# A change to a kernel

A Trainium2 kernel in raw Bass. Each change is traced through the code before it is run; then its result is given, and at the end why.

## The inputs

From the reference program:

~~~python
kernel_name = 'mk_gnn_preln_d4_gnn_r64_5a35c5'
~~~

The reference program's inputs, by name, type and shape:

~~~text
x: float32 [10000, 512]
src: int32 [5000]
dst: int32 [5000]
edge_attr_128: float32 [5000, 128]
edge_type_8: int32 [5000]
edge_weight: float32 [5000]
L0_gnn_W1: float32 [640, 1280]
L0_gnn_b1: float32 [1280]
L0_gnn_W2: float32 [1280, 1280]
L0_gnn_b2: float32 [1280]
L0_gnn_W3: float32 [1792, 640]
L0_gnn_b3: float32 [640]
L0_gnn_W4: float32 [640, 512]
L0_gnn_b4: float32 [512]
L1_gnn_W: float32 [512, 512]
L1_gnn_a_src: float32 [8, 64]
L1_gnn_a_dst: float32 [8, 64]
L1_gnn_et_emb: float32 [8, 8]
L1_gnn_ln_gamma: float32 [512]
L1_gnn_ln_beta: float32 [512]
L2_gnn_W: float32 [512, 512]
L2_gnn_b: float32 [512]
L3_gnn_W_gcn: float32 [512, 128]
L3_gnn_b_gcn: float32 [128]
L3_gnn_W_fc: float32 [512, 128]
L3_gnn_b_fc: float32 [512]
~~~

## The kernel

This version passes the check below. Parts that the changes do not touch are left out, as marked.

~~~python
import concourse.bass as bass
from concourse import mybir
from contextlib import ExitStack
F32 = mybir.dt.float32
F32R = mybir.dt.float32r
I32 = mybir.dt.int32
U32 = mybir.dt.uint32
U16 = mybir.dt.uint16
ALU = mybir.AluOpType
ACT = mybir.ActivationFunctionType
P = 128
NODES = 10000
EDGES = 5000
F = 512
FE = 128
IN = F + FE
HID = 2 * IN
KF = F // P
KI = IN // P
KH = HID // P
HEADS = 8
HD = F // HEADS
GW = F // 2
HALF = IN // 2
GROUP = 4
NEW = P - 1
ET = 40
EG = ET // GROUP
ER = EG // 2
NT = 80
NG = NT // GROUP
NR = NG // 2
# ... lines 33 to 38 stand in the diff
assert ET * NEW >= EDGES and NT * P >= NODES and (ET - 1) * NEW < EDGES
def group_rows(table, g, cols):
    return table[bass.ds(g * (GROUP * P), GROUP * P), 0:cols].rearrange("(j p) f -> p j f", p=P)
def tiles(x, width=F):
    return [x[:, i // GROUP, i % GROUP, 0:width] for i in range(2 * GROUP)]
def over(ap, shape):
    return ap.broadcast_to(shape)
def layer_norm_stats(dve, rows, st, steps, base, var_ready):
    for i, row in enumerate(rows):
        dve.bn_stats(st["raw"][:, i, :], row).then_inc(steps, 1)
    dve.wait_ge(steps, base + len(rows))
    dve.sem_inc(st["go"], 1)
    for i in range(len(rows)):
        dve.bn_aggr(st["mv"][:, i, :], st["raw"][:, i, :]).then_inc(var_ready, 1)
def layer_norm_std(act, st, eps):
    return act.activation(st["std"][:, :], st["mv"][:, :, 1], ACT.Sqrt, bias=eps[:, 0:1])
def layer_norm_scale(dve, st, steps, base, norm_ready, times=None):
    dve.reciprocal(st["rstd"][:, :], st["std"][:, :]).then_inc(steps, 1)
    dve.wait_ge(steps, base)
    if times is not None:
        dve.tensor_tensor(st["rstd"][:, :], st["rstd"][:, :], times, ALU.mult).then_inc(steps, 1)
        dve.wait_ge(steps, base + 1)
    dve.scalar_tensor_tensor(out=st["shift"][:, :], in0=st["mv"][:, :, 0], scalar=-1.0, in1=st["rstd"][:, :],
# ... lines 62 to 74 left out
    def sem(self, name):
        self.sems.append(self.nc.alloc_semaphore(name))
        return self.sems[-1]
# ... lines 78 to 87 left out
def split_on_act(act, raw, hi, loaded, count, hi_done):
    act.wait_ge(loaded, count)
# ... lines 90 to 93 left out
def three(pe, out, a, b, first, last):
# ... lines 95 to 97 left out
    return pe.matmul(out, al, bh, start=False, stop=last)
def prepare(nc, core, a, keep, l0):
    sem = core.sem
# ... lines 101 to 111 left out
    with ExitStack() as st:
# ... lines 113 to 117 left out
        last = sb("last", [P, ET])
# ... lines 119 to 146 left out
        def blocks(engine, body):
            with engine.Fori(0, KH // 2 - 1) as it:
# ... lines 149 to 152 left out
        with nc.Block() as block:
# ... lines 154 to 224 left out
            def _(dve):
# ... lines 226 to 241 left out
                step(dve.tensor_tensor(last[:, :], dst_i[:, :], nxt_i[:, :], ALU.not_equal))
                step(dve.tensor_tensor(val[:, :], last[:, :], slot_i[:, :], ALU.mult))
# ... lines 244 to 247 left out
                step(dve.tensor_tensor(val2[:, :], last[:, :], move[:, :], ALU.mult))
# ... lines 249 to 293 left out
                with dve.Fori(0, KH // 2 - 1) as it:
# ... lines 295 to 361 left out
def layer0_edges(nc, core, a, keep, l0, T0):
    sem = core.sem
    idx_staged, go = sem("b_idx"), sem("b_go")
    x_loaded = [sem("b_x0"), sem("b_x1")]
    attr_loaded = [sem("b_attr0"), sem("b_attr1")]
    dve_init = sem("b_init")
    ln_step, var_ready, std_ready, norm_ready, h_ready = (sem("b_" + n) for n in ("lnstep", "var", "std", "norm", "h"))
# ... lines 369 to 376 left out
    with ExitStack() as st:
# ... lines 378 to 397 left out
        with nc.Block() as block:
            @block.gpsimd
            def _(pool):
                with pool.Fori(0, ER + 1) as r:
# ... lines 402 to 405 left out
                    for i in range(2 * GROUP):
                        pool.indirect_dma_start(X[:, i // GROUP, i % GROUP, :], None, a["x"][:, :],
                                                bass.IndirectOffsetOnAxis(idx[:, i:i + 1], 0),
                                                bounds_check=NODES - 1, oob_is_err=False).then_inc(x_loaded[i // GROUP], 16)
                    pool.wait_ge(x_loaded[0], r * 64 + 64)
                    pool.wait_ge(x_loaded[1], r * 64 + 64)
                    pool.sem_inc(go, 1)
            @block.sync
            def _(sp):
                for b in range(2):
                    sp.dma_start(attr[:, b, :, :], a["attr_win"][:, b, :, :]).then_inc(attr_loaded[b], 16)
                with sp.Fori(0, ER) as r:
# ... lines 418 to 425 left out
                for b in range(2):
                    sp.wait_ge(attr_loaded[b], 16 * (ER + 1))
            @block.scalar
            def _(act):
# ... lines 430 to 437 left out
                def norm(r):
# ... lines 439 to 460 left out
                def edge_rows(r, t):
                    nr, nb, during, last = turn_plan(r, t)
# ... lines 463 to 474 left out
                    transposed(nr, nb, last)
                act.wait_ge(dve_init, 4)
                norm(0)
                transposed(0, 0, range(KI))
                with act.Fori(0, ER) as r:
# ... lines 480 to 495 left out
            def _(dve):
# ... lines 497 to 501 left out
                def norm(r):
                    dve.wait_ge(x_loaded[0], r * 64 + 64)
                    dve.wait_ge(x_loaded[1], r * 64 + 64)
# ... lines 505 to 530 left out
                def edge_rows(r, t):
                    nr, nb, during, last = turn_plan(r, t)
# ... lines 533 to 545 left out
                    transposed(nr, nb, last)
                norm(0)
                transposed(0, 0, range(KI))
                with dve.Fori(0, ER) as r:
# ... lines 550 to 554 left out
                    for m in range(KH):
# ... lines 556 to 559 left out
                        if m == 4:
                            norm(r + 1)
# ... lines 562 to 565 left out
            def _(pe):
# ... lines 567 to 588 left out
                def second(r, b, j):
                    t = 4 * b + j
                    nr, nb, during, last = turn_plan(r, t)
# ... lines 592 to 603 left out
                    transpose(nr, nb, last)
# ... lines 605 to 616 left out
                with pe.Fori(0, ER) as r:
# ... lines 618 to 629 left out
def layer0_nodes(nc, core, a, keep, T0, x1):
    sem = core.sem
    w3_loaded, w_loaded, w_hi, w_lo, init = sem("c_w3"), sem("c_w"), sem("c_whi"), sem("c_wlo"), sem("c_init")
    x_loaded = [sem("c_x0"), sem("c_x1")]
# ... lines 634 to 636 left out
    ln_step, var_ready, std_ready, norm_ready, h_ready = (sem("c_" + n) for n in ("lnstep", "var", "std", "norm", "h"))
# ... lines 638 to 642 left out
    GT = 2 * GROUP
    with ExitStack() as st:
# ... lines 645 to 662 left out
        with nc.Block() as block:
            @block.sync
            def _(sp):
                def load(g, b):
                    sp.dma_start(X[:, b, :, :], group_rows(a["x"], g, F)).then_inc(x_loaded[b], 16)
# ... lines 668 to 686 left out
                with sp.Fori(0, NR - 2) as r:
# ... lines 688 to 695 left out
                for r in (NR - 2, NR - 1):
                    sp.wait_ge(tp_ready, r * TPR + 2 * KF)
                    for b in range(2):
                        if r == NR - 1:
                            load(b, b)
                        elif b:
                            load_last(X, b, x_loaded)
# ... lines 703 to 712 left out
                for b in range(2):
                    sp.wait_ge(stored[b], 16 * NR)
                    sp.wait_ge(x_loaded[b], 16 * (NR + 1) + 32 * b)
            @block.gpsimd
            def _(pool):
# ... lines 718 to 721 left out
                def round_(r, late):
                    pool.tensor_copy(idx[:, :], keep["slot"][:, bass.ds(r * GT, GT)]).then_inc(idx_staged, 1)
                    pool.wait_ge(idx_staged, r + 1)
                    pool.wait_ge(u_out, r * (2 * GT) + 4)
                    pool.sem_inc(go, 1)
                    for i in range(GT):
                        pool.indirect_dma_start(G[:, i // GROUP, i % GROUP, :], None, T0[:, :],
                                                bass.IndirectOffsetOnAxis(idx[:, i:i + 1], 0),
                                                bounds_check=ROWS_E - 1, oob_is_err=False).then_inc(run_loaded[i // GROUP], 16)
                    for b in range(2):
                        pool.wait_ge(res_loaded[b], r * 16 + (16 + late * b))
                        pool.tensor_tensor(XB[:, b, :, :], XB[:, b, :, :], over(b4[:, :].unsqueeze(1), [P, GROUP, F]),
                                           ALU.add).then_inc(res_ready, 1)
                    for b in range(2):
                        pool.wait_ge(run_loaded[b], r * 64 + 64)
                    pool.sem_inc(go, 1)
                with pool.Fori(0, NR - 1) as r:
                    round_(r, 0)
                round_(NR - 1, 32)
            @block.scalar
            def _(act):
# ... lines 743 to 767 left out
                with act.Fori(0, NR) as r:
# ... lines 769 to 778 left out
            def _(dve):
                def stats(r, late, first):
                    if first % GROUP == 0:
                        b = first // GROUP
                        dve.wait_ge(x_loaded[b], r * 16 + (16 + late * b))
# ... lines 784 to 820 left out
                def round_(r, late):
                    for j in range(GROUP):
                        add_run(r, 0, j)
                    for j in range(GROUP):
                        add_run(r, 1, j)
                        hidden(r, 0, Z_SLOT[j])
                        stats(r + 1, late, 2 * j)
                    for j in range(GROUP):
                        if j == 0:
                            scale(r + 1)
                        add_residual(r, 0, j)
                        hidden(r, 1, Z_SLOT[j])
                    for j in range(GROUP):
                        add_residual(r, 1, j)
                        turned_rows(r + 1, (2 * j, 2 * j + 1))
# ... lines 836 to 841 left out
                with dve.Fori(0, NR - 2) as r:
                    round_(r, 0)
                for r in (NR - 2, NR - 1):
                    round_(r, 32)
            @block.tensor
            def _(pe):
# ... lines 848 to 889 left out
                with pe.Fori(0, NR) as r:
# ... lines 891 to 901 left out
def layer1_messages(nc, core, a, keep, x1, msg, logit):
    sem = core.sem
# ... lines 904 to 906 left out
    x_loaded = [sem("d_x0"), sem("d_x1")]
    ln_step, var_ready, std_ready, norm_ready, h_ready = (sem("d_" + n) for n in ("lnstep", "var", "std", "norm", "h"))
# ... lines 909 to 913 left out
    with ExitStack() as st:
# ... lines 915 to 931 left out
        with nc.Block() as block:
# ... lines 933 to 943 left out
            def _(pool):
                pool.memset(diag[:, :, :, :], 0.0).then_inc(diag_set, 1)
                def gather(g, b, before, turned):
                    pool.wait_ge(x_loaded[b], before)
# ... lines 948 to 954 left out
                    for i in range(2 * GROUP):
                        pool.indirect_dma_start(X[:, b, i // GROUP, i % GROUP, :], None, x1[:, :],
                                                bass.IndirectOffsetOnAxis(idx[:, b, i:i + 1], 0),
                                                bounds_check=ROWS_N - 1, oob_is_err=False).then_inc(x_loaded[b], 16)
# ... lines 959 to 961 left out
                with pool.Fori(0, ER) as r:
                    gather(r * 2 + 1, 1, r * 128, r * 16)
                    gather(r * 2 + 2, 0, r * 128 + 128, r * 16 + 8)
                pool.wait_ge(x_loaded[0], 128 * (ER + 1))
                pool.wait_ge(x_loaded[1], 128 * ER)
                pool.sem_inc(go, 1)
            @block.scalar
            def _(act):
# ... lines 970 to 998 left out
                with act.Fori(0, ER) as r:
# ... lines 1000 to 1021 left out
            def _(dve):
                def stats(b, q, loaded):
                    if q == 0:
                        dve.wait_ge(x_loaded[b], loaded)
# ... lines 1026 to 1067 left out
                with dve.Fori(0, ER) as r:
# ... lines 1069 to 1084 left out
            def _(pe):
# ... lines 1086 to 1117 left out
                with pe.Fori(0, ER) as r:
# ... lines 1119 to 1143 left out
def layer1_softmax(nc, core, a, keep, logit, match):
    sem = core.sem
    loaded, same_ready, turned, flat, fwd_done, bwd_done, shifted, exped, back, out_done = (
        sem("s_" + n) for n in ("loaded", "same", "turned", "flat", "fwd", "bwd", "shift", "exp", "back", "out"))
    built = sem("s_built")
    with ExitStack() as st:
# ... lines 1150 to 1157 left out
        with nc.Block() as block:
            @block.sync
            def _(sp):
                sp.dma_start(ids[:, :], a["dst_flat"].broadcast_to([HEADS, ROWS_E])).then_inc(loaded, 16)
# ... lines 1162 to 1181 left out
            def _(dve):
# ... lines 1183 to 1188 left out
                dve.wait_ge(loaded, 16)
# ... lines 1190 to 1199 left out
def layer1_sums(nc, core, a, keep, msg, prob, match, T1):
    sem = core.sem
# ... lines 1202 to 1206 left out
    with ExitStack() as st:
# ... lines 1208 to 1217 left out
        with nc.Block() as block:
            @block.sync
            def _(sp):
                with sp.Fori(0, EG) as g:
# ... lines 1222 to 1229 left out
            def _(act):
                with act.Fori(0, EG) as g:
# ... lines 1232 to 1237 left out
            def _(pool):
                pool.wait_ge(init, 1)
                with pool.Fori(0, EG) as g:
# ... lines 1241 to 1250 left out
            def _(dve):
# ... lines 1252 to 1271 left out
                def group(g, last):
                    for j in range(GROUP):
                        if j < GROUP - 2:
                            split(g, j + 2)
                        elif not last:
# ... lines 1277 to 1280 left out
                with dve.Fori(0, EG - 1) as g:
# ... lines 1282 to 1314 left out
def layer1_nodes(nc, core, a, keep, x1, T1, x2):
    sem = core.sem
    w_loaded, init, idx_staged, go = sem("n_w"), sem("n_init"), sem("n_idx"), sem("n_go")
    x_loaded = [sem("n_x0"), sem("n_x1")]
    run_loaded = [sem("n_g0"), sem("n_g1")]
    ln_step, var_ready, std_ready, norm_ready, h_ready = (sem("n_" + n) for n in ("lnstep", "var", "std", "norm", "h"))
    ln2_step, var2_ready, std2_ready, norm2_ready, n_ready = (sem("n2_" + n) for n in ("lnstep", "var", "std", "norm", "n"))
    res_ready, added, times_gamma, out_ready = sem("n_res"), sem("n_added"), sem("n_gamma"), sem("n_out")
    stored = sem("n_stored")
    GT = 2 * GROUP
    with ExitStack() as st:
# ... lines 1326 to 1333 left out
        def rounds(engine, body):
            with engine.Fori(0, NR // 2 - 1) as q:
                for rb in range(2):
                    body(q, rb, True, True)
            body(NR // 2 - 1, 0, True, False)
            body(NR // 2 - 1, 1, False, False)
        def following(q, rb):
            return (q, 1) if rb == 0 else (q + 1, 0)
        with nc.Block() as block:
            @block.sync
            def _(sp):
                sp.dma_start(gamma[:, :], a["L1_gnn_ln_gamma"].rearrange("(o n) -> o n", o=1).broadcast_to([P, F])).then_inc(w_loaded, 16)
                sp.dma_start(beta[:, :], a["L1_gnn_ln_beta"].rearrange("(o n) -> o n", o=1).broadcast_to([P, F])).then_inc(w_loaded, 16)
                def load(q, rb):
                    for b in range(2):
                        sp.dma_start(X[:, rb, b, :, :], group_rows(x1, q * 4 + (2 * rb + b), F)).then_inc(x_loaded[rb], 16)
                def body(q, rb, one_more, two_more):
                    for b in range(2):
                        sp.wait_ge(out_ready, q * 16 + (8 * rb + 4 * b + 4))
                        sp.dma_start(group_rows(x2, q * 4 + (2 * rb + b), XW), O[:, b, :, :]).then_inc(stored, 16)
                    if two_more:
                        load(q + 1, rb)
# ... lines 1356 to 1360 left out
            def _(pool):
# ... lines 1362 to 1364 left out
                def gather(q, rb):
                    r = q * 2 + rb
# ... lines 1367 to 1369 left out
                    for i in range(GT):
                        pool.indirect_dma_start(G[:, rb, i // GROUP, i % GROUP, :], None, T1[:, :],
                                                bass.IndirectOffsetOnAxis(idx[:, i:i + 1], 0),
                                                bounds_check=ROWS_T - 1, oob_is_err=False).then_inc(run_loaded[rb], 16)
                    pool.wait_ge(run_loaded[rb], q * 128 + 128)
                    pool.sem_inc(go, 1)
                def body(q, rb, one_more, two_more):
                    r = q * 2 + rb
                    pool.wait_ge(h_ready, r * GT + GT)
                    pool.sem_inc(go, 1)
                    for b in range(2):
                        pool.tensor_tensor(X[:, rb, b, :, :], X[:, rb, b, :, :], over(beta[:, :].unsqueeze(1), [P, GROUP, F]),
                                           ALU.add).then_inc(res_ready, 1)
                    if one_more:
                        pool.wait_ge(out_ready, r * GT)
                        pool.sem_inc(go, 1)
                        gather(*following(q, rb))
# ... lines 1387 to 1389 left out
            def _(act):
                def norm1(q, rb):
                    r = q * 2 + rb
# ... lines 1393 to 1396 left out
                    for i in range(GT):
                        relu_norm(act, H[:, i // GROUP, i % GROUP, :], X[:, rb, i // GROUP, i % GROUP, :], one, i).then_inc(h_ready, 1)
                def body(q, rb, one_more, two_more):
                    r = q * 2 + rb
# ... lines 1401 to 1403 left out
                    for i in range(GT):
                        g = G[:, rb, i // GROUP, i % GROUP, :]
                        act.activation(g, g, ACT.Identity, bias=two["shift"][:, i:i + 1],
                                       scale=two["rstd"][:, i:i + 1]).then_inc(n_ready, 1)
                    if one_more:
                        norm1(*following(q, rb))
# ... lines 1410 to 1412 left out
            def _(dve):
                dve.wait_ge(w_loaded, 32)
                def stats1(q, rb, rows):
                    if 0 in rows:
                        dve.wait_ge(x_loaded[rb], q * 32 + 32)
                    for i in rows:
                        dve.bn_stats(one["raw"][:, i, :], X[:, rb, i // GROUP, i % GROUP, :]).then_inc(ln_step, 1)
                def mean1(q, rb):
                    r = q * 2 + rb
# ... lines 1422 to 1425 left out
                def scale1(q, rb):
                    r = q * 2 + rb
                    dve.wait_ge(std_ready, r + 1)
                    layer_norm_scale(dve, one, ln_step, r * 9 + 9, norm_ready)
                def body(q, rb, one_more, two_more):
                    r = q * 2 + rb
                    sums = [G[:, rb, i // GROUP, i % GROUP, :] for i in range(GT)]
                    dve.wait_ge(run_loaded[rb], q * 128 + 128)
# ... lines 1434 to 1442 left out
                    if one_more:
                        nxt = following(q, rb)
# ... lines 1445 to 1452 left out
                    layer_norm_scale(dve, two, ln2_step, r * 9 + 9, norm2_ready)
                    if one_more:
                        stats1(*nxt, (3, 4, 5, 6, 7))
                        mean1(*nxt)
                    dve.wait_ge(stored, r * 32)
                    dve.tensor_copy(O[:, :, :, F:XW].rearrange("p b j c -> p (b j) c"),
                                    over(keep["dis"][:, bass.ds(r * GT, GT)].unsqueeze(2), [P, GT, XW - F])).then_inc(times_gamma, 1)
                    for i in range(GT + 1):
                        if i < GT:
                            dve.wait_ge(n_ready, r * GT + (i + 1))
                            dve.tensor_tensor(sums[i], sums[i], gamma[:, :], ALU.mult).then_inc(times_gamma, 1)
                        if i == GT - 1 and one_more:
                            scale1(*nxt)
                        if i:
                            if (i - 1) % GROUP == 0:
                                dve.wait_ge(res_ready, r * 2 + ((i - 1) // GROUP + 1))
                            dve.wait_ge(times_gamma, r * 9 + (i + 1))
                            dve.tensor_tensor(O[:, (i - 1) // GROUP, (i - 1) % GROUP, 0:F], sums[i - 1],
                                              X[:, rb, (i - 1) // GROUP, (i - 1) % GROUP, :], ALU.add).then_inc(out_ready, 1)
                stats1(0, 0, range(GT))
                mean1(0, 0)
                scale1(0, 0)
                rounds(dve, body)
def layer2_edges(nc, core, a, keep, x2, match, T2):
    sem = core.sem
    go = sem("f_go")
    x_loaded = [sem("f_x0"), sem("f_x1")]
    ln_step, var_ready, std_ready, norm_ready, h_ready = (sem("f_" + n) for n in ("lnstep", "var", "std", "norm", "h"))
    init, masked, y_hi, y_lo, sum_ready, row_ready = (sem("f_" + n) for n in ("init", "masked", "yhi", "ylo", "sum", "row"))
    t_out = [sem("f_o0"), sem("f_o1")]
    stored = [sem(f"f_st{b}") for b in range(GROUP)]
    RS = 2
    GT = 2 * GROUP
    W = XW
    HW = W // 2
    with ExitStack() as st:
        sb = lambda n, s, d=F32: core.sb(st, "f_" + n, s, d)
        X = sb("X", [P, ET, XW])
        stt = core.stats(st, "f")
        zeros = sb("zeros", [P, HW])
        heads = sb("heads", [P, ET, ET], F32R)
        Yh, Yl = sb("Yh", [P, GROUP, W], F32R), sb("Yl", [P, GROUP, W], F32R)
        T = sb("T", [P, GROUP, W])
        s = core.ps(st, "f_s_ps", [P, 2 * RS, 512])
        c = core.ps(st, "f_c_ps", [P, 2, 512])
        def tile(r, i, width=F):
            return X[:, bass.ds(r * GT + i, 1), 0:width].rearrange("p o f -> p (o f)")
        with nc.Block() as block:
            @block.sync
            def _(sp):
                with sp.Fori(0, EG) as g:
                    for j in range(GROUP):
                        for h in range(2):
                            sp.wait_ge(t_out[h], g * GROUP + (j + 1 + RS))
                        sp.dma_start(T2[bass.ds((g * GROUP + j) * P, P), :], T[:, j, 0:F + 2]).then_inc(stored[j], 16)
                for h in range(2):
                    sp.wait_ge(t_out[h], ET + 1 + RS)
                sp.dma_start(T2[ROWS_E:ROWS_T, :], T[0:ET, 0, 0:F + 2]).then_inc(stored[0], 16)
                for j in range(GROUP):
                    sp.wait_ge(stored[j], 16 * EG + (16 if j == 0 else 0))
# ... lines 1513 to 1521 stand in the diff
            @block.scalar
            def _(act):
                def norm_row(r, i):
                    relu_norm(act, tile(r, i), tile(r, i), stt, i).then_inc(h_ready, 1)
                def root(r):
                    act.wait_ge(var_ready, r * GT + GT)
                    layer_norm_std(act, stt, keep["eps"]).then_inc(std_ready, 1)
                    act.wait_ge(norm_ready, r + 1)
                def split(r, i):
                    act.wait_ge(h_ready, r * GT + (i + 1))
                    act.wait_ge(masked, r + (i // GT + 1))
                    act.wait_ge(row_ready, r * GT + (i + 1))
                    act.copy(Yh[:, i % GROUP, :], tile(r, i, W)).then_inc(y_hi, 1)
                def out(r, i):
                    j = i % GROUP
                    act.wait_ge(sum_ready, r * GT + (i + 1))
                    act.wait_ge(stored[j], r * 32 + 16 * (i // GROUP))
                    act.copy(T[:, j, HW:W], s[:, 2 * (i % RS) + 1, 0:HW]).then_inc(t_out[1], 1)
                def round_(r, last):
                    for i in range(GT):
                        if not (last and i >= GT - 2):
                            split(r, i + 2)
                        out(r, i)
                        if i >= GROUP and not last:
                            if i == GROUP:
                                root(r + 1)
                            norm_row(r + 1, 2 * i - GT)
                            norm_row(r + 1, 2 * i - GT + 1)
# ... lines 1550 to 1554 left out
                with act.Fori(0, ER - 1) as r:
                    round_(r, False)
                round_(ER - 1, True)
                act.wait_ge(row_ready, ET + GROUP + 1)
                act.wait_ge(stored[0], 16 * EG)
                act.copy(T[0:ET, 0, HW:W], c[0:ET, 1, 0:HW]).then_inc(t_out[1], 1)
            @block.vector
            def _(dve):
                dve.memset(zeros[:, :], 0.0).then_inc(init, 1)
                head_matrix(dve, keep, heads).then_inc(init, 1)
                def stats(r, i):
                    dve.bn_stats(stt["raw"][:, i, :], tile(r, i)).then_inc(ln_step, 1)
                def scale(r):
                    ends = X[:, bass.ds(r * GT, GT), F:XW]
                    own = X[0:1, bass.ds(r * GT, GT), F:XW]
                    dve.tensor_scalar(own, own, 0.0, None, ALU.mult).then_inc(masked, 1)
                    dve.wait_ge(ln_step, r * 10 + GT)
                    dve.sem_inc(stt["go"], 1)
                    for i in range(GT):
                        dve.bn_aggr(stt["mv"][:, i, :], stt["raw"][:, i, :]).then_inc(var_ready, 1)
                    dve.wait_ge(masked, r + 1)
                    dve.wait_ge(std_ready, r + 1)
                    layer_norm_scale(dve, stt, ln_step, r * 10 + 9, norm_ready, ends[:, :, 0])
                def split(r, i):
                    dve.wait_ge(y_hi, r * GT + (i + 1))
                    dve.tensor_tensor(Yl[:, i % GROUP, :], tile(r, i, W), Yh[:, i % GROUP, :].bitcast(F32),
                                      ALU.subtract).then_inc(y_lo, 1)
                def round_(r, last, loaded):
                    for i in range(GT):
                        j = i % GROUP
                        if i < GROUP and not last:
                            if i == 0:
                                for b in range(2):
                                    dve.wait_ge(x_loaded[b], loaded[b])
                            stats(r + 1, 2 * i)
                            stats(r + 1, 2 * i + 1)
                        if not (last and i >= GT - 2):
                            split(r, i + 2)
                        dve.wait_ge(sum_ready, r * GT + (i + 1))
                        dve.wait_ge(stored[j], r * 32 + 16 * (i // GROUP))
                        dve.tensor_copy(T[:, j, 0:HW], s[:, 2 * (i % RS), 0:HW]).then_inc(t_out[0], 1)
                        if i == GROUP - 1 and not last:
                            scale(r + 1)
                dve.wait_ge(x_loaded[0], 128)
                for i in range(GT):
                    stats(0, i)
                scale(0)
                split(0, 0)
                split(0, 1)
                with dve.Fori(0, 2) as q:
                    round_(q * 2, False, (q * 128 + 128, q * 128 + 128))
                    round_(q * 2 + 1, False, (q * 128 + 256, q * 128 + 128))
                round_(ER - 1, True, None)
                dve.wait_ge(row_ready, ET + GROUP + 1)
                dve.wait_ge(stored[0], 16 * EG)
                dve.tensor_copy(T[0:ET, 0, 0:HW], c[0:ET, 0, 0:HW]).then_inc(t_out[0], 1)
            @block.tensor
            def _(pe):
                pe.sem_inc(t_out[0], RS)
                pe.sem_inc(t_out[1], RS)
                pe.sem_inc(row_ready, GROUP)
                pe.wait_ge(init, 2)
                for h in range(2):
                    pe.matmul(c[0:ET, h, 0:HW], zeros[:, 0:ET], zeros[:, :], start=True, stop=False)
                for r in range(ER):
                    for i in range(GT):
                        j, b = i % GROUP, i % RS
                        t = r * GT + i
                        pe.wait_ge(y_lo, t + 1)
                        for h in range(2):
                            pe.wait_ge(t_out[h], t + 1)
                        own = match[:, t, :]
                        head = heads[:, t, :]
                        for h in range(2):
                            w = slice(HW * h, HW * h + HW)
                            pe.matmul(s[:, 2 * b + h, 0:HW], own, Yh[:, j, w], start=True, stop=False)
                            mm = pe.matmul(s[:, 2 * b + h, 0:HW], own, Yl[:, j, w], start=False, stop=True)
                        mm.then_inc(sum_ready, 1)
                        for h in range(2):
# ... lines 1634 to 1640 left out
def layer2_nodes(nc, core, a, keep, x2, T2, x3):
    sem = core.sem
    w_loaded, w_hi, w_lo, init = sem("g_w"), sem("g_whi"), sem("g_wlo"), sem("g_init")
    idx_staged, go = sem("g_idx"), sem("g_go")
    RING = 4
    x_loaded = [sem(f"g_x{u}") for u in range(RING)]
    run_loaded, stored = ([sem(f"g_{n}{b}") for b in range(2)] for n in ("run", "st"))
    ln_step, var_ready, std_ready, norm_ready, h_ready = (sem("g_" + n) for n in ("lnstep", "var", "std", "norm", "h"))
# ... lines 1649 to 1652 left out
    with ExitStack() as st:
# ... lines 1654 to 1668 left out
        def groups(engine, body):
            with engine.Fori(0, NG // RING - 1) as it:
# ... lines 1671 to 1678 left out
        with nc.Block() as block:
            @block.sync
            def _(sp):
                def load(it, u):
                    sp.dma_start(X[:, u, :, :], group_rows(x2, it * RING + u, XW)).then_inc(x_loaded[u], 16)
# ... lines 1684 to 1699 left out
            def _(pool):
                pool.memset(G[:, :, :, :], 0.0).then_inc(init, 1)
                pool.wait_ge(init, 1)
                def gather(it, u):
# ... lines 1704 to 1711 left out
                    for j in range(GROUP):
                        pool.indirect_dma_start(G[:, b, j, :], None, T2[:, :],
                                                bass.IndirectOffsetOnAxis(idx[:, b, j:j + 1], 0),
                                                bounds_check=ROWS_T - 1, oob_is_err=False).then_inc(run_loaded[b], 16)
# ... lines 1716 to 1728 left out
            def _(act):
# ... lines 1730 to 1747 left out
                def body(it, u):
                    nxt = (it, u + 1) if u < 3 else (it + 1, 0)
                    two = (it, u + 2) if u < 2 else (it + 1, u - 2)
                    turn, norm = there(it, u, 1), there(it, u, 2)
                    if turn:
                        turned(*nxt, 0)
                    if norm:
# ... lines 1755 to 1758 left out
                    if norm:
                        norm_rows(*two, (0, 1))
                    relu(it, u, 1)
                    if norm:
# ... lines 1763 to 1766 left out
                    if norm:
# ... lines 1768 to 1778 left out
            def _(dve):
                def stats(it, u):
                    dve.wait_ge(x_loaded[u], it * 16 + 16)
# ... lines 1782 to 1822 left out
                def body(it, u):
                    nxt = (it, u + 1) if u < 3 else (it + 1, 0)
                    two = (it, u + 2) if u < 2 else (it + 1, u - 2)
                    turn, norm = there(it, u, 1), there(it, u, 2)
                    if norm:
# ... lines 1828 to 1831 left out
                    if norm:
# ... lines 1833 to 1836 left out
                    if norm:
# ... lines 1838 to 1843 left out
                    if norm:
# ... lines 1845 to 1864 left out
                def product(it, u, j):
                    pe.wait_ge(biased, it * 16 + (4 * u + j + 1))
                    for c in range(KF):
                        if j == 0:
                            pe.wait_ge(tp_free, it * 16 + (4 * u + c + 1 + 2))
                        mm = three(pe, o[:, j, :], (hTh[:, u % 2, c, j * P:(j + 1) * P], hTl[:, u % 2, c, j * P:(j + 1) * P]),
                                   (Wh[:, c, :], Wl[:, c, :]), c == 0, c == KF - 1)
                    mm.then_inc(o_ready, 1)
                def body(it, u):
                    nxt = (it, u + 1) if u < 3 else (it + 1, 0)
                    for j in range(GROUP):
                        product(it, u, j)
                        if there(it, u, 1):
                            for c in ((0,), (1,), (2, 3), ())[j]:
                                turn(*nxt, c)
                pe.sem_inc(tp_free, 2)
                pe.sem_inc(biased, GROUP)
                pe.sem_inc(out_ready, GROUP)
                for c in range(KF):
                    turn(0, 0, c)
                pe.wait_ge(w_lo, 1)
                groups(pe, body)
def layer3_edges(nc, core, a, keep, x3, match, T3):
    sem = core.sem
    w_loaded, w_hi, w_lo, const_ready, const_out, init = (sem("h_" + n) for n in ("w", "whi", "wlo", "const", "constout", "init"))
    go = sem("h_go")
    x_loaded = [sem("h_x0"), sem("h_x1")]
    ln_step, var_ready, std_ready, norm_ready, h_ready = (sem("h_" + n) for n in ("lnstep", "var", "std", "norm", "h"))
    tp_ready, tp_free, hT_hi = sem("h_tp"), sem("h_tpfree"), sem("h_hThi")
    m_ready, m_out, y_ready, y_out = sem("h_m"), sem("h_mout"), sem("h_y"), sem("h_yout")
    y_read = sem("h_yread")
    sum_ready, rows_done, row_hi, row_lo = (sem("h_" + n) for n in ("sum", "rows", "rowhi", "rowlo"))
    sum_hi, sum_lo, z_ready, z_out = sem("h_sumhi"), sem("h_sumlo"), sem("h_z"), sem("h_zout")
    stored = [sem(f"h_st{b}") for b in range(GROUP)]
    D = FE
    GP = GROUP * P
    with ExitStack() as st:
        sb = lambda n, s, d=F32: core.sb(st, "h_" + n, s, d)
        X = sb("X", [P, ET, F])
        H = sb("H", [P, 2, GROUP, F])
        stt = core.stats(st, "h")
        hTh, hTl = sb("hTh", [P, KF, GP], F32R), sb("hTl", [P, KF, GP], F32R)
        Wraw, Wh, Wl = sb("Wraw", [P, KF, D]), sb("Wh", [P, KF, D], F32R), sb("Wl", [P, KF, D], F32R)
        Wf, Wfh, Wfl = sb("Wf", [P, F]), sb("Wfh", [P, F], F32R), sb("Wfl", [P, F], F32R)
        bg, bgw = sb("bg", [P, 1]), sb("bgw", [P, P])
        bf, const = sb("bf", [P, F]), sb("const", [P, F])
        M = sb("M", [P, GP])
        Y = sb("Y", [P, GROUP, D])
        zeros = sb("zeros", [P, P])
        heads = sb("heads", [P, ET, ET], F32R)
        Ch, Cl = sb("Ch", [P, ET], F32R), sb("Cl", [P, ET], F32R)
        Sh, Sl = sb("Sh", [P, GP], F32R), sb("Sl", [P, GP], F32R)
        Z = sb("Z", [P, GROUP, F])
# ... lines 1918 to 1923 left out
        def both(b):
            return slice(GROUP * b, GROUP * b + GROUP)
        def rounds(engine, body):
            with engine.Fori(0, ER - 1) as r:
                for b in range(2):
                    body(r * 2 + b, b, True, True)
            body(EG - 2, 0, True, False)
            body(EG - 1, 1, False, False)
        with nc.Block() as block:
            @block.sync
            def _(sp):
                sp.dma_start(Wraw[:, :, :], a["L3_gnn_W_gcn"].rearrange("(k p) n -> p k n", p=P)).then_inc(w_loaded, 16)
                sp.dma_start(Wf[:, :], a["WfT"]).then_inc(w_loaded, 16)
                sp.dma_start(bg[:, :], a["L3_gnn_b_gcn"].rearrange("(p o) -> p o", o=1)).then_inc(w_loaded, 16)
                sp.dma_start(bf[:, :], a["L3_gnn_b_fc"].rearrange("(o n) -> o n", o=1).broadcast_to([P, F])).then_inc(w_loaded, 16)
                with sp.Fori(0, EG) as g:
                    for j in range(GROUP):
                        sp.wait_ge(z_out, g * GROUP + (j + 1 + 2))
                        sp.dma_start(T3[bass.ds((g * GROUP + j) * P, P), :], Z[:, j, :]).then_inc(stored[j], 16)
                sp.wait_ge(z_out, ET + 1 + 2)
                sp.dma_start(T3[ROWS_E:ROWS_T, :], Z[0:ET, 0, :]).then_inc(stored[0], 16)
                for j in range(GROUP):
                    sp.wait_ge(stored[j], 16 * EG + (16 if j == 0 else 0))
# ... lines 1947 to 1955 stand in the diff
            @block.scalar
            def _(act):
                def root(g, b):
                    act.wait_ge(var_ready, g * 4 + 4)
                    act.activation(stt["std"][:, both(b)], stt["mv"][:, both(b), 1], ACT.Sqrt, bias=keep["eps"][:, 0:1]).then_inc(std_ready, 1)
                def norm_rows(g, b, rows):
                    act.wait_ge(norm_ready, g + 1)
                    for j in rows:
                        relu_norm(act, H[:, b, j, :], X[:, bass.ds(g * GROUP + j, 1), :].rearrange("p o f -> p (o f)"),
                                  stt, GROUP * b + j).then_inc(h_ready, 1)
                def turned(g, c):
                    act.wait_ge(m_ready, g)
                    act.wait_ge(tp_ready, g * 4 + (c + 1))
                    act.copy(hTh[:, c, :], tp[:, c % 2, :]).then_inc(hT_hi, 1)
                def messages(g):
                    act.wait_ge(m_ready, g + 1)
                    act.wait_ge(y_ready, g)
                    act.copy(M[:, :], m[:, :]).then_inc(m_out, 1)
                def body(g, b, turn, norm):
                    if turn:
                        for c in range(KF):
                            turned(g + 1, c)
                    act.wait_ge(sum_ready, g + 1)
                    act.wait_ge(z_ready, g * GROUP)
                    act.copy(Sh[:, :], sT[:, :]).then_inc(sum_hi, 1)
                    if norm:
# ... lines 1982 to 1985 left out
                    if norm:
# ... lines 1987 to 1999 left out
            def _(dve):
# ... lines 2001 to 2003 left out
                def mean(g, b):
                    dve.wait_ge(ln_step, g * 5 + 4)
                    dve.sem_inc(stt["go"], 1)
                    for i in range(GROUP * b, GROUP * b + GROUP):
                        dve.bn_aggr(stt["mv"][:, i, :], stt["raw"][:, i, :]).then_inc(var_ready, 1)
                def scale(g, b):
                    n = both(b)
                    dve.wait_ge(std_ready, g + 1)
                    dve.reciprocal(stt["rstd"][:, n], stt["std"][:, n]).then_inc(ln_step, 1)
                    dve.wait_ge(ln_step, g * 5 + 5)
                    dve.scalar_tensor_tensor(out=stt["shift"][:, n], in0=stt["mv"][:, n, 0], scalar=-1.0, in1=stt["rstd"][:, n],
                                             op0=ALU.mult, op1=ALU.mult).then_inc(norm_ready, 1)
                def turned(g, c):
                    dve.wait_ge(hT_hi, g * 4 + (c + 1))
                    dve.tensor_tensor(hTl[:, c, :], tp[:, c % 2, :], hTh[:, c, :].bitcast(F32), ALU.subtract).then_inc(tp_free, 1)
                def weigh(g):
                    dve.wait_ge(y_ready, g + 1)
                    dve.wait_ge(y_read, g)
                    dve.tensor_tensor(Y[:, :, :], y[:, :].rearrange("p (j d) -> p j d", d=D),
                                      over(keep["wgt"][:, bass.ds(g * GROUP, GROUP)].unsqueeze(2), [P, GROUP, D]),
                                      ALU.mult).then_inc(y_out, 1)
                def out(g, j):
                    dve.wait_ge(z_ready, g * GROUP + (j + 1))
                    dve.wait_ge(stored[j], g * 16)
                    dve.tensor_tensor(Z[:, j, :], z[:, j % 2, :], const[:, :], ALU.add).then_inc(z_out, 1)
                def body(g, b, turn, norm):
                    if norm:
                        dve.wait_ge(x_loaded[b], g * 32 + (128 - 32 * b))
                    for j in range(GROUP):
                        if norm:
                            stats(g + 2, b, j)
                        if turn:
                            turned(g + 1, j)
                    if norm:
                        mean(g + 2, b)
                    dve.wait_ge(sum_hi, g + 1)
                    dve.tensor_tensor(Sl[:, :], sT[:, :], Sh[:, :].bitcast(F32), ALU.subtract).then_inc(sum_lo, 1)
                    if norm:
                        scale(g + 2, b)
                    out(g, 0)
                    out(g, 1)
                    if turn:
                        weigh(g + 1)
                    out(g, 2)
                    out(g, 3)
                dve.memset(zeros[:, :], 0.0).then_inc(init, 1)
                head_matrix(dve, keep, heads).then_inc(init, 1)
                for g in range(2):
                    dve.wait_ge(x_loaded[g], 64)
                    for j in range(GROUP):
                        stats(g, g, j)
                    mean(g, g)
                    scale(g, g)
                split_on_dve(dve, Wraw[:, :, :], Wh[:, :, :], Wl[:, :, :], w_hi, 1, w_lo)
                split_on_dve(dve, Wf[:, :], Wfh[:, :], Wfl[:, :], w_hi, 2, w_lo)
                dve.tensor_copy(bgw[:, :], over(bg[:, 0:1], [P, P])).then_inc(w_lo, 1)
                for c in range(KF):
                    turned(0, c)
                dve.wait_ge(const_ready, 1)
                dve.tensor_tensor(const[:, :], z[:, 0, :], bf[:, :], ALU.add).then_inc(const_out, 1)
                weigh(0)
                dve.wait_ge(const_out, 1)
                rounds(dve, body)
                dve.wait_ge(row_hi, 1)
                dve.tensor_tensor(Cl[:, :], cT[:, 0:ET], Ch[:, :].bitcast(F32), ALU.subtract).then_inc(row_lo, 1)
                dve.wait_ge(z_ready, ET + 1)
                dve.wait_ge(stored[0], 16 * EG)
                dve.tensor_tensor(Z[0:ET, 0, :], z[0:ET, 0, :], const[0:ET, :], ALU.add).then_inc(z_out, 1)
            @block.tensor
            def _(pe):
                def turn(g, b, c):
                    pe.wait_ge(h_ready, g * 4 + 4)
                    pe.wait_ge(tp_free, g * 4 + (c + 1))
                    for j in range(GROUP):
                        mm = pe.transpose(tp[:, c % 2, j * P:(j + 1) * P], H[:, b, j, c * P:(c + 1) * P], keep["ident"][:, :])
                    mm.then_inc(tp_ready, 1)
                def product(g):
# ... lines 2081 to 2095 left out
                def body(g, b, following, norm):
# ... lines 2097 to 2135 left out
def layer3_nodes(nc, core, a, keep, x3, T3, out):
    sem = core.sem
    w_loaded, wide, const_ready, const_out = sem("i_w"), sem("i_wide"), sem("i_const"), sem("i_constout")
    idx_staged, go, filled = sem("i_idx"), sem("i_go"), sem("i_fill")
    x_loaded, run_loaded, stored = ([sem(f"i_{n}{b}") for b in range(2)] for n in ("x", "g", "st"))
    out_ready = sem("i_out")
    with ExitStack() as st:
# ... lines 2143 to 2149 left out
        with nc.Block() as block:
            @block.sync
            def _(sp):
# ... lines 2153 to 2155 left out
                with sp.Fori(0, NR) as r:
                    for b in range(2):
                        sp.wait_ge(stored[b], r * 16)
                        sp.dma_start(X[:, b, :, :], group_rows(x3, r * 2 + b, F)).then_inc(x_loaded[b], 16)
            @block.gpsimd
            def _(pool):
                with pool.Fori(0, NR) as r:
                    for b in range(2):
# ... lines 2164 to 2170 left out
                        for i in range(GROUP):
                            pool.indirect_dma_start(G[:, b, i, :], None, T3[:, :], bass.IndirectOffsetOnAxis(idx[:, b, i:i + 1], 0),
                                                    bounds_check=ROWS_T - 1, oob_is_err=False).then_inc(run_loaded[b], 16)
            @block.scalar
            def _(act):
# ... lines 2176 to 2180 left out
                with act.Fori(0, NR - 1) as r:
# ... lines 2182 to 2195 left out
            def _(dve):
# ... lines 2197 to 2200 left out
                with dve.Fori(0, NR) as r:
                    for b in range(2):
                        dve.wait_ge(x_loaded[b], r * 16 + 16)
# ... lines 2204 to 2209 left out
def program(nc, a, out, stop_after=9):
    core = Core(nc)
    with core.whole:
# ... lines 2213 to 2222 left out
        def table(name, rows, width, last):
            return out if last == stop_after else nc.dram_tensor(name, (rows, width), F32).ap()
        T0 = table("T0", ROWS_E, IN, 1)
        x1 = table("x1", ROWS_N, F, 2)
        T1 = table("T1", ROWS_T, F, 3)
        x2 = table("x2", ROWS_N, XW, 4)
        T2 = table("T2", ROWS_T, F + 2, 5)
        x3 = table("x3", ROWS_N, F, 6)
# ... lines 2231 to 2263 left out
def lay_out(inputs, np):
# ... lines 2265 to 2278 left out
    after = np.concatenate([nxt[1:, :ET], nxt[1:2, 1:]])
    after[0] = dw[0]
# ... lines 2281 to 2283 left out
    count = windows(src, np, ET, ROWS_N, ROWS_N)
    count[0] = ROWS_N
# ... lines 2286 to 2308 left out
~~~

## The check

Each version is built for the chip and then run in the instruction-level simulator with its race detector on. The run must end, and the outputs must be finite and agree with the reference within bounds. A version can fail by a data race, a semaphore race, a deadlock, NaN or inf, wrong values, a read of memory that it has not written, or a refusal by the build. The simulator fills memory that was never written with NaN and refuses most reads of bytes that still belong to an earlier tile.

## Change 1, to the kernel above

~~~diff
--- before.py
+++ after.py
@@ -33,6 +33,7 @@
 ROWS_E = ET * P
 ROWS_N = NT * P
 ROWS_T = ROWS_E + ET
+AHEAD = 3
 EPS = 1e-5
 XW = F + 4
 FAR = 1.0e6
@@ -1513,9 +1514,10 @@
             @block.gpsimd
             def _(pool):
                 for t in range(ET):
-                    r, i = t // GT, t % GT
-                    if i == 0 and r >= 2:
-                        pool.wait_ge(x_loaded[r % 2], 128 * (r // 2))
+                    r = t // GT
+                    if t >= AHEAD:
+                        rb, ib = (t - AHEAD) // GT, (t - AHEAD) % GT
+                        pool.wait_ge(x_loaded[rb % 2], 128 * (rb // 2) + 16 * ib + 16)
                         pool.sem_inc(go, 1)
                     pool.indirect_dma_start(X[:, t, :], None, x2[:, :], bass.IndirectOffsetOnAxis(keep["src"][:, t:t + 1], 0),
                                             bounds_check=ROWS_N - 1, oob_is_err=False).then_inc(x_loaded[r % 2], 16)
@@ -1947,9 +1949,10 @@
             @block.gpsimd
             def _(pool):
                 for t in range(ET):
-                    g, j = t // GROUP, t % GROUP
-                    if j == 0 and g >= 2:
-                        pool.wait_ge(x_loaded[g % 2], 64 * (g // 2))
+                    g = t // GROUP
+                    if t >= AHEAD:
+                        gb, jb = (t - AHEAD) // GROUP, (t - AHEAD) % GROUP
+                        pool.wait_ge(x_loaded[gb % 2], 64 * (gb // 2) + 16 * jb + 16)
                         pool.sem_inc(go, 1)
                     pool.indirect_dma_start(X[:, t, :], None, x3[:, :], bass.IndirectOffsetOnAxis(keep["src"][:, t:t + 1], 0),
                                             bounds_check=ROWS_N - 1, oob_is_err=False).then_inc(x_loaded[g % 2], 16)
~~~

### Trace

1. The diff, hunk by hunk.
 - Hunk 1 adds the constant `AHEAD = 3`.
 - Hunk 2, `layer2_edges`, gpsimd block: the wait at each 8-tile round start becomes a wait before every gather from t=3 on. It touches `x_loaded[0..1]` and `go`; the gather into `X[:, t, :]` and its `then_inc(x_loaded[r % 2], 16)` are unchanged.
 - Hunk 3, `layer3_edges`, gpsimd block: the same change with 4-tile groups; `x_loaded[g % 2]`, `go`, `X[:, t, :]`.

2. Names and operands. `AHEAD` is global and is read after its definition. In hunk 2 `i` is dropped, and the gather uses only `t` and `r`. In hunk 3 `j` is dropped, and only `t` and `g` are used. No operand, shape or allocation changes, so there is no space question and nothing new for the build to judge. This closes.

3. Destination bytes. `X` is `[P, ET, XW]` in layer 2 and `[P, ET, F]` in layer 3, with ET=40. Each t writes its own slice once, so no gather overwrites an earlier one and none of the new waits guards a buffer reuse. More or fewer gathers in flight cannot collide in SBUF.

4. Layer 2, first trips. t=0, 1, 2: no wait; three DMAs are issued, each later adding 16 to `x_loaded[0]`. t=3: rb=0, ib=0, wait `x_loaded[0] >= 16`. The increments outstanding on that semaphore then come from DMAs 0, 1 and 2. Which of them can make it 16? Question: does the value 16 identify DMA 0?

5. Testing that question. The Trainium skill's page "DMA: Bandwidth & Descriptors" says that a DMA's 16 is made of one +1 from each engine finishing independently, that SWDGE posts it on all 16 engines, and that when two DMAs in flight share one semaphore a wait for an earlier one can pass on the later one's early completions. Its advice is one semaphore per in-flight slot. Here three indirect DMAs from the Pool queue share `x_loaded[0]`. The value 16 may be 10 from DMA 0 and 6 from DMA 1. The same page says completion order on a queue is not guaranteed. So different increments can meet the wait, and no printed line orders DMA 1 or 2 behind DMA 0's completion.

6. Middle trips, layer 2. t=4: wait >=32 with DMAs 0..3 issued, 64 possible. t=9: ib=6, wait >=112, while DMAs 0..7 are issued on semaphore 0 (128 possible) and DMA 8 is on semaphore 1. Still ambiguous. t=10: t-AHEAD=7, rb=0, ib=7, wait `x_loaded[0] >= 128`; only DMAs 0..7 have been issued on it, so this equals the whole and is exact. t=11: rb=1, ib=0, wait `x_loaded[1] >= 16` with DMAs 8, 9, 10 in flight: ambiguous again.

7. Do the consumers' waits break as well? DVE waits `dve.wait_ge(x_loaded[0], 128)` for round 0. Round 2 begins at t=16, and the Pool has already passed the exact wait for 128 at t=10. So no increment of round 2 can stand in for round 0. For round 1, t=18 waits on DMA 15: `x_loaded[1] >= 128`; the next gather on semaphore 1 is t=24, later in Pool order. So that wait is exact too. Round 2: t=26 waits DMA 23, `x_loaded[0] >= 256`, before t=32. The DVE targets (128,128), (256,128), (256,256), (384,256) are all multiples of a full round, so data consumption stays sound. Wrong values do not follow from this.

8. Last trips, layer 2. t=39: t-AHEAD=36, rb=4, ib=4, wait `x_loaded[0] >= 256+64+16=336`, with DMAs 32..38 issued on semaphore 0 (368 possible): ambiguous. Total at the end is 384, which DVE's wait for 384 covers. Deadlock? Every Pool wait names increments of DMAs already issued, and the gathers wait on no consumer. The value is always reached. This closes.

9. `go`. Its count rises from 3 (rounds 2..4) to 37. In the printed lines of `layer2_edges`, only the Pool touches it. No wait on it shows there.

10. Layer 3. t=3: gb=0, jb=0, wait `x_loaded[0] >= 16` with DMAs 0, 1, 2 outstanding on it: the same ambiguity. t=6: DMA 3, wait >=64, exact, since group 2 begins at t=8. t=7: `x_loaded[1] >= 16` with DMAs 4, 5, 6: ambiguous. t=10: DMA 7, `x_loaded[1] >= 64`, exact, before t=12. DVE's targets 64, then `g * 32 + (128 - 32 * b)` = 128 for g=0,b=0 and 128 for g=1,b=1, remain whole groups. Last, t=39: DMA 36, gb=9, `x_loaded[1] >= 64*4+16=272`, with DMAs 36, 37, 38 in flight: ambiguous.

11. Could the intermediate wait be treated as harmless because it is only a throttle? Nothing reads DMA t-3's data because of it, so the outputs do not depend on it. But the check lists a semaphore race on its own, separately from a data race. The removed waits, `128 * (r // 2)` and `64 * (g // 2)`, were each the full sum of all DMAs issued so far on that semaphore, met by one set of increments only. Other printed Pool waits have the same property: `pool.wait_ge(x_loaded[0], r * 64 + 64)` after four gathers of 16, and `pool.wait_ge(run_loaded[rb], q * 128 + 128)` after eight. The new ones ask for a partial sum.

12. Weighing. Slices, data consumption, progress and build legality all close. What remains is the partial-sum wait, first at t=3 in layer 2 (`x_loaded[0] >= 16` with three unordered DMAs each adding 16), repeated in layer 3. It is present on every schedule because the three gathers are issued with no wait between them. The forecast is a semaphore race in `layer2_edges`. The residual chance of passing rests on the detector treating DMAs of one Pool queue as ordered.

Verdict before the run: it fails with a semaphore race (chance of passing: 14 in 100).

### Result

The version failed with a semaphore race.

~~~text
SemaphoreRace: Pool (I-7933) waits for semaphore $101 f_x0 >= 16, which can be met by Pool (I-7925) (incremented it to 16) and also by Pool (I-7931) (incremented it to 48): on hardware the wait may pass after either.
~~~

## Trying a fix

Steps 4 and 5 found it: I-7933 is the wait at t=3 for `f_x0` >= 16, I-7925 gather 0 and I-7931 gather 2. Each semaphore needs at most one unfinished gather; four, indexed by `t % GROUP`, keep `AHEAD = 3` and even round counts. Step 10's layer 3 needs the same.

~~~diff
--- before.py
+++ after.py
@@ -1478,5 +1478,5 @@
     sem = core.sem
     go = sem("f_go")
-    x_loaded = [sem("f_x0"), sem("f_x1")]
+    x_loaded = [sem(f"f_x{u}") for u in range(GROUP)]
     ln_step, var_ready, std_ready, norm_ready, h_ready = (sem("f_" + n) for n in ("lnstep", "var", "std", "norm", "h"))
     init, masked, y_hi, y_lo, sum_ready, row_ready = (sem("f_" + n) for n in ("init", "masked", "yhi", "ylo", "sum", "row"))
@@ -1515,11 +1515,10 @@
             def _(pool):
                 for t in range(ET):
-                    r = t // GT
                     if t >= AHEAD:
-                        rb, ib = (t - AHEAD) // GT, (t - AHEAD) % GT
-                        pool.wait_ge(x_loaded[rb % 2], 128 * (rb // 2) + 16 * ib + 16)
+                        back = t - AHEAD
+                        pool.wait_ge(x_loaded[back % GROUP], 16 * (back // GROUP) + 16)
                         pool.sem_inc(go, 1)
                     pool.indirect_dma_start(X[:, t, :], None, x2[:, :], bass.IndirectOffsetOnAxis(keep["src"][:, t:t + 1], 0),
-                                            bounds_check=ROWS_N - 1, oob_is_err=False).then_inc(x_loaded[r % 2], 16)
+                                            bounds_check=ROWS_N - 1, oob_is_err=False).then_inc(x_loaded[t % GROUP], 16)
             @block.scalar
             def _(act):
@@ -1587,6 +1586,6 @@
                         if i < GROUP and not last:
                             if i == 0:
-                                for b in range(2):
-                                    dve.wait_ge(x_loaded[b], loaded[b])
+                                for u in range(GROUP):
+                                    dve.wait_ge(x_loaded[u], loaded)
                             stats(r + 1, 2 * i)
                             stats(r + 1, 2 * i + 1)
@@ -1598,5 +1597,6 @@
                         if i == GROUP - 1 and not last:
                             scale(r + 1)
-                dve.wait_ge(x_loaded[0], 128)
+                for u in range(GROUP):
+                    dve.wait_ge(x_loaded[u], 32)
                 for i in range(GT):
                     stats(0, i)
@@ -1605,6 +1605,6 @@
                 split(0, 1)
                 with dve.Fori(0, 2) as q:
-                    round_(q * 2, False, (q * 128 + 128, q * 128 + 128))
-                    round_(q * 2 + 1, False, (q * 128 + 256, q * 128 + 128))
+                    round_(q * 2, False, q * 64 + 64)
+                    round_(q * 2 + 1, False, q * 64 + 96)
                 round_(ER - 1, True, None)
                 dve.wait_ge(row_ready, ET + GROUP + 1)
@@ -1891,5 +1891,5 @@
     w_loaded, w_hi, w_lo, const_ready, const_out, init = (sem("h_" + n) for n in ("w", "whi", "wlo", "const", "constout", "init"))
     go = sem("h_go")
-    x_loaded = [sem("h_x0"), sem("h_x1")]
+    x_loaded = [sem(f"h_x{u}") for u in range(GROUP)]
     ln_step, var_ready, std_ready, norm_ready, h_ready = (sem("h_" + n) for n in ("lnstep", "var", "std", "norm", "h"))
     tp_ready, tp_free, hT_hi = sem("h_tp"), sem("h_tpfree"), sem("h_hThi")
@@ -1950,11 +1950,10 @@
             def _(pool):
                 for t in range(ET):
-                    g = t // GROUP
                     if t >= AHEAD:
-                        gb, jb = (t - AHEAD) // GROUP, (t - AHEAD) % GROUP
-                        pool.wait_ge(x_loaded[gb % 2], 64 * (gb // 2) + 16 * jb + 16)
+                        back = t - AHEAD
+                        pool.wait_ge(x_loaded[back % GROUP], 16 * (back // GROUP) + 16)
                         pool.sem_inc(go, 1)
                     pool.indirect_dma_start(X[:, t, :], None, x3[:, :], bass.IndirectOffsetOnAxis(keep["src"][:, t:t + 1], 0),
-                                            bounds_check=ROWS_N - 1, oob_is_err=False).then_inc(x_loaded[g % 2], 16)
+                                            bounds_check=ROWS_N - 1, oob_is_err=False).then_inc(x_loaded[t % GROUP], 16)
             @block.scalar
             def _(act):
@@ -2032,5 +2031,6 @@
                 def body(g, b, turn, norm):
                     if norm:
-                        dve.wait_ge(x_loaded[b], g * 32 + (128 - 32 * b))
+                        for u in range(GROUP):
+                            dve.wait_ge(x_loaded[u], g * 16 + 48)
                     for j in range(GROUP):
                         if norm:
@@ -2053,5 +2053,6 @@
                 head_matrix(dve, keep, heads).then_inc(init, 1)
                 for g in range(2):
-                    dve.wait_ge(x_loaded[g], 64)
+                    for u in range(GROUP):
+                        dve.wait_ge(x_loaded[u], g * 16 + 16)
                     for j in range(GROUP):
                         stats(g, g, j)
~~~

Gather t+4 shares the semaphore of gather t and is issued only after the Pool's wait for t, so every Pool wait asks for the full issued sum and later increments follow those that DVE counts. Both layers end at 160 per semaphore, ten gathers of 16. New risks are two more semaphores per phase, which likely fit, and a left-out line that uses `x_loaded`. Neither looks probable, so a pass is expected. Chance of passing: 88 in 100.

The patched version passed the check.

The run confirms the patched version in the simulator; it was not run on a chip. The patch cures the fault: three gathers stay in flight, at the price of two more semaphores in each phase. "Each semaphore needs at most one unfinished gather" is too strong as a general rule: the waits before the change allowed eight, or four in layer 3, and asked for their full sum. The layer 3 hunks were not tested alone.

## Why change 1 failed

The rule comes from the message: different increments must not be able to meet one wait. Before the change, `128 * (r // 2)` and `64 * (g // 2)` asked for every increment issued so far on the semaphore, so only one set could meet them.

By the code, a chip would lose only the exactness of the throttle. DVE waited for whole rounds or groups, and the Pool waits for the full sum of a round or group before it issues the next gather on that semaphore, so the race does not reach the outputs; no chip run is shown.

The trace in hindsight. The forecast was right. Step 4 found the pair, with step 5 supplying the mechanism. Two steps overstate. Step 1 puts the old wait at "each" round start, but `r >= 2` and `g >= 2` left rounds and groups 0 and 1 without one, as step 9's count of 3 has it for layer 2. Step 11's "The new ones ask for a partial sum" does not hold for all of them. In layer 2 the waits at t=10, 18, 26 and 34 (ib=7) are full sums, and in layer 3 the nine with jb=3 (t=6 to 38) are too, as steps 6, 7 and 10 found for several. The result settles step 12's doubt whether the detector orders gathers of one Pool queue: it does not order their completion increments. The layer 3 repeat in step 10 was not reported; the patched version replaces that wait too. No deciding step rests on left-out lines.

To carry over. When a throttle is tightened to wait for one DMA among several in flight, check that every increment which its target does not count is ordered after the wait or after the increments that it counts; otherwise give each in-flight slot its own semaphore.
